# A change to a kernel

A Trainium2 kernel in raw Bass. Each change is traced through the code before it is run; then its result is given, and at the end why.

## The inputs

The reference program's inputs, by name, type and shape:

~~~text
x: float32 [12500, 256]
src: int32 [200000]
dst: int32 [200000]
edge_weight: float32 [200000]
L0_gnn_W: float32 [256, 256]
L0_gnn_b: float32 [256]
L0_gnn_W1: float32 [256, 256]
L0_gnn_b1: float32 [256]
L0_gnn_W2: float32 [256, 256]
L0_gnn_b2: float32 [256]
L0_mix_w_qkv: float32 [256, 768]
L0_mix_b_qkv: float32 [768]
L0_mix_kln_g: float32 [32]
L0_mix_kln_b: float32 [32]
L0_mix_vln_g: float32 [32]
L0_mix_vln_b: float32 [32]
L0_mix_w1: float32 [256, 256]
L0_mix_b1: float32 [256]
L0_mix_w2: float32 [256, 256]
L0_mix_b2: float32 [256]
L0_ffn_gamma: float32 [256]
L0_ffn_beta: float32 [256]
L0_ffn_Wr: float32 [256, 8]
L0_ffn_br: float32 [8]
L0_ffn_W1: float32 [8, 256, 512]
L0_ffn_b1: float32 [8, 512]
L0_ffn_W2: float32 [8, 512, 256]
L0_ffn_b2: float32 [8, 256]
~~~

## The kernel

This version passes the check below. Parts that the changes do not touch are left out, as marked.

~~~python
from contextlib import ExitStack
import concourse.bass as bass
from concourse import mybir
P = 128
N_NODES, D, N_EDGES = 12500, 256, 200000
HEADS, HEADC = 8, 32
N_EXPERTS, HIDDEN = 8, 512
EPS = 1e-5
DC = D // P
HC = HIDDEN // P
BLOCKS = -(-N_NODES // P)
assert BLOCKS % 2 == 0
NODES = BLOCKS * P
# ... lines 14 to 16 left out
STEP_TILES = 16
STEPS = 104
TILES = STEPS * STEP_TILES
# ... lines 20 to 23 left out
DST_BITS = 14
SPARE = 6
assert ((1 << DST_BITS) - NODES) % (SPARE * P) == 0 and NODES < 1 << DST_BITS and SPARE * D <= TILES
GRANULE_BITS = 3
GRANULE = 1 << GRANULE_BITS
LOT = 28
# ... lines 30 to 46 left out
SIDE = LOT // SIDES
# ... lines 48 to 53 left out
TOP = 2
X_UNROLL = 4
PARTS = (70, 28)
assert sum(PARTS) == BLOCKS
PART_FROM = (0, PARTS[0])
LOGIT_BLOCKS = -(-BLOCKS * N_EXPERTS // D)
assert PARTS[0] >= 2 * LOGIT_BLOCKS and LOGIT_BLOCKS % 2 == 0
GROUPS = len(PARTS) * N_EXPERTS
# ... lines 62 to 68 stand in the diff
DOWN = HC * D + D
PLACE_CHUNK = 14
assert all(n % PLACE_CHUNK == 0 for n in PARTS)
BACK = 7
TAIL = 4
BACK_CHUNKS, TAIL_CHUNKS = PARTS[0] // BACK, PARTS[1] // TAIL
assert BACK_CHUNKS * BACK == PARTS[0] and TAIL_CHUNKS * TAIL == PARTS[1] and BACK_CHUNKS % 2 == 0
F32, I32, BF16 = mybir.dt.float32, mybir.dt.int32, mybir.dt.bfloat16
# ... lines 77 to 79 left out
def start_after(eng, sem, count):
    if not isinstance(count, int) or count > 0:
        eng.wait_ge(sem, count)
class Shared:
    pass
def gps_layer(nc, A, out):
    with ExitStack() as whole:
# ... lines 87 to 97 left out
        k.sb = lambda name, shape, dt=F32, ctx=whole: ctx.enter_context(nc.sbuf_tensor(name, shape, dt))
        k.ps = lambda name, shape, ctx: ctx.enter_context(nc.psum_tensor(name, shape, F32))
        k.records, k.granules = [], []
        for r in range(2):
            records = nc.dram_tensor(f"records{r}", [P * TILES // GRANULE, 2 * GRANULE], F32).ap()
            k.granules.append(records)
            k.records.append(records.rearrange("g (r w) -> (g r) w", w=2))
        k.place_dram = nc.dram_tensor("place_dram", [2, LOTS, BLOCKS], BF16).ap()
        k.places_dram = nc.dram_tensor("places_dram", [STEPS, STEP_TILES], I32).ap()
        k.xn_dram = nc.dram_tensor("xn_dram", [NODES + AHEAD * P, D], F32).ap()
# ... lines 108 to 114 stand in the diff
        k.ident = k.sb("ident", [P, P])
        k.ones = k.sb("ones", [P, P])
        k.eps = k.sb("eps", [P, 1])
        k.arena = k.sb("arena", [P, 7 * DC * D])
        parts = iter(range(0, 7 * DC * D, DC * D))
        wide = lambda: k.arena[:, bass.ds(next(parts), DC * D)].rearrange("p (c n) -> p c n", c=DC)
# ... lines 121 to 137 left out
        with ExitStack() as sums:
# ... lines 139 to 146 left out
            def naturals(eng, n, count):
                _, values = nc.values_load_multi_w_load_instructions(
# ... lines 149 to 170 left out
def sort_phases(k, ctx):
# ... lines 172 to 174 left out
    def lent(columns, dt=F32):
        s.taken += columns
        assert s.taken <= BLOCKS * D
        return room[:, s.taken - columns:s.taken].bitcast(dt)
    s.lent = lent
# ... lines 180 to 182 left out
    s.before = lent(LOT * P // 2, BF16).rearrange("p (c e) -> p c e", e=P)
# ... lines 184 to 200 left out
def setup(k, s):
    nc, A = k.nc, k.A
    with ExitStack() as ctx:
        sb = lambda name, shape, dt=F32: k.sb(name, shape, dt, ctx)
        lent = s.lent
# ... lines 206 to 225 left out
        row_i = sb("row_i", [P, 1], I32)
        row = sb("row", [P, 1])
# ... lines 228 to 277 left out
        zero_made, zeroed = k.sem("zero_made"), k.sem("zeroed")
# ... lines 279 to 291 left out
        with nc.Block() as block:
            @block.sync
            def _(sp):
# ... lines 295 to 300 left out
                sp.wait_ge(zero_made, 1)
                for r in range(2):
                    for half in range(2):
# ... lines 304 to 309 stand in the diff
                sp.dma_start(k.xn_dram[NODES:, :].rearrange("(t p) d -> p t d", p=P), pad).then_inc(zeroed, 16)
                sp.wait_ge(rows_cast, 1)
                with nc.allow_non_contiguous_dma(reason="rows of 98 words, two for each lot"):
# ... lines 313 to 316 left out
                sp.wait_ge(places_ready, 1)
                sp.dma_start(k.places_dram, places_i[0:STEPS, :]).then_inc(places_out, 16)
                sp.wait_ge(places_out, 16)
# ... lines 320 to 326 stand in the diff
                    for to, b in ((gcn_b, A["gnn_b"]), (gcn_b1, A["gnn_b1"]), (k.mix_b1, A["mix_b1"])):
                        act.dma_start(to[:, :], col(b)).then_inc(small_in, 16)
                    act.dma_start(bqkv[:, :], A["b_qkv"].rearrange("(a n) -> a n", a=1)).then_inc(small_in, 16)
# ... lines 330 to 343 left out
                with act.Fori(0, LOTS // 4) as i:
                    for r in range(4):
                        act.wait_ge(hist_done, 4 * i + r + 1 + HIST_CREDIT)
                        act.activation(s.counts[0:CNT_ROWS, bass.ds(4 * i + r, 1), :],
                                       ps_cnt[r][0:CNT_ROWS, 0:BLOCKS].unsqueeze(1), ACT.Copy).then_inc(cnt_copied, 1)
                for w, to in enumerate((gcn_WT, k.wqT)):
                    act.wait_ge(wT_ready, w + 1)
                    act.activation(to[:, :, :], psW[:, :, 0:D], ACT.Copy).then_inc(wT_copied, 1)
                act.wait_ge(folded, 1)
                act.activation(k.gcn_w[:, :, :], psO[:, :].rearrange("p (c n) -> p c n", c=DC),
                               ACT.Copy).then_inc(fold_copied, 1)
                act.wait_ge(turned_done, 1)
                act.activation(place_rows[:, :, :],
                               ps_cnt[3][0:LOTS, 0:2 * P].rearrange("p (j b) -> p j b", j=2)[:, :, 0:BLOCKS],
                               ACT.Copy).then_inc(rows_cast, 1)
            @block.gpsimd
            def _(pool):
                pool.iota(iota_i[:, :], pattern=[[1, P]], base=0, channel_multiplier=0).then_inc(iota_made, 1)
                pool.iota(step_tile_i[:, :], pattern=[[1, STEP_TILES]], base=0,
                          channel_multiplier=STEP_TILES).then_inc(iota_made, 1)
                pool.iota(row_i[:, :], pattern=[[0, 1]], base=-2, channel_multiplier=1).then_inc(iota_made, 1)
                pool.iota(granule_i[:, :], pattern=[[1, GROUPS_OUT * P]], base=0, channel_multiplier=0).then_inc(iota_made, 1)
                pool.iota(granule_col_i[:, :], pattern=[[P, GROUPS_OUT]], base=NOWHERE // 2,
                          channel_multiplier=1).then_inc(iota_made, 1)
# ... lines 368 to 375 left out
                pool.affine_select(out=k.ident[:, :], in_=k.ident[:, :], compare_op=ALU.not_equal, fill=1.0,
                                   base=0, pattern=[[-1, P]], channel_multiplier=1).then_inc(diag_made, 1)
                pool.affine_select(out=tri[:, :], in_=tri[:, :], compare_op=ALU.is_gt, fill=0.0,
                                   base=0, pattern=[[1, P]], channel_multiplier=-1).then_inc(diag_made, 1)
                pool.affine_select(out=k.valid[:, :], in_=k.valid[:, :], compare_op=ALU.is_ge, fill=0.0,
                                   base=N_NODES - 1, pattern=[[-P, BLOCKS]],
                                   channel_multiplier=-1).then_inc(diag_made, 1)
                pool.affine_select(out=differ[:, :], in_=differ[:, :], compare_op=ALU.not_equal, fill=1.0,
                                   base=0, pattern=[[-1, P]], channel_multiplier=1).then_inc(diag_made, 1)
                pool.wait_ge(diag_made, 4)
                pool.affine_select(out=differ[:, :], in_=differ[:, :], compare_op=ALU.not_equal, fill=-1.0,
                                   base=1, pattern=[[-1, P]], channel_multiplier=1).then_inc(diag_made, 1)
            @block.vector
            def _(dve):
# ... lines 390 to 410 left out
                dve.tensor_copy(row[:, :], row_i[:, :]).then_inc(const_cast, 1)
# ... lines 412 to 415 left out
                dve.tensor_scalar(is_block[:, :], row[:, :], float(BLOCKS - 2), None, ALU.is_lt).then_inc(const_cast, 1)
                dve.tensor_scalar(s.before[0:CNT_ROWS, :, :],
                                  k.iota_row[0:CNT_ROWS, 0:LOT].unsqueeze(2).to_broadcast([CNT_ROWS, LOT, P]),
                                  row[0:CNT_ROWS, :], None, ALU.is_gt).then_inc(const_cast, 1)
# ... lines 420 to 424 left out
                dve.tensor_scalar(tmp_i, src, P - 1, 14, ALU.bitwise_and, ALU.logical_shift_left).then_inc(piece_done, 1)
                dve.wait_ge(piece_done, 1)
                dve.tensor_copy(s.pieces[:, 0, :], tmp_i).then_inc(piece_done, 1)
                dve.tensor_scalar(block_i, dst, (P - 1) << 7, None, ALU.bitwise_and).then_inc(piece_done, 1)
                dve.wait_ge(piece_done, 3)
                dve.tensor_copy(s.pieces[:, 1, :], block_i).then_inc(piece_done, 1)
                dve.tensor_scalar(tmp_i, dst, P - 1, None, ALU.bitwise_and).then_inc(piece_done, 1)
# ... lines 432 to 442 left out
                dve.tensor_scalar(edges_i[:, :], upto[:, LOTS - 1:LOTS], float(P - 1), None, ALU.add).then_inc(offs, 1)
# ... lines 444 to 447 left out
                dve.tensor_scalar(odd_i[:, :], ahead_i[:, :], GRANULE - 1, None, ALU.bitwise_and).then_inc(offs, 1)
# ... lines 449 to 461 left out
                dve.tensor_scalar(run3_i[:, :], run_i[:, :], float(GRANULE - 1), None, ALU.add).then_inc(offs, 1)
# ... lines 463 to 610 left out
    ctx = ExitStack()
    with ctx:
        sb = lambda name, shape, dt=F32: k.sb(name, shape, dt, ctx)
# ... lines 614 to 627 left out
        lane2 = sb("sort_lane2", [P, LOT, 2], BF16)
# ... lines 629 to 821 left out
def degrees_rows_table(k):
    nc, A = k.nc, k.A
    TRIPS = TILES // P
    GROUP = P // 2
# ... lines 826 to 836 left out
    HIGH, LOW = P // 32, 32
    EW_PIECES = 3
    WIDE = EW_PIECES * HIGH
    HALF_BANK = GROUP // 2
    READY = [BLOCKS * P * j // TILES_USED for j in range(TRIPS)] + [BLOCKS]
    assert TRIPS * P == TILES and HALF_BANK * WIDE <= 512 and HEAD + 1 == LEAD and LEAD + 3 < NORMS <= GROUPS_T + LEAD
    assert all(READY[j + 1] <= NORM * (2 * j + 2 + LEAD) for j in range(TRIPS))
    with ExitStack() as ctx:
        sb = lambda name, shape, dt=F32: k.sb(name, shape, dt, ctx)
        lent = k.acc[:, BLOCKS - 2 * TRIPS:, :].rearrange("p (r g) w -> p r g w", r=2)
# ... lines 847 to 867 left out
        of_block = sb("rows_of_block", [P, 2, BLOCKS])
        at_high = sb("rows_at_high", [P, GROUP, HIGH], BF16)
        at_low = sb("rows_at_low", [P, 2, GROUP, LOW], BF16)
        weighted = sb("rows_weighted", [P, 2, GROUP, EW_PIECES, HIGH], BF16)
# ... lines 872 to 910 left out
        ready = lambda j: range(READY[j], READY[j + 1])
# ... lines 912 to 920 left out
        with nc.Block() as block:
# ... lines 922 to 1214 left out
            def _(pe):
# ... lines 1216 to 1235 left out
                for g in range(GROUPS_T + 2):
                    r = g % 2
                    if g < GROUPS_T:
# ... lines 1239 to 1241 left out
                        for t in range(GROUP):
                            at = t % HALF_BANK * WIDE
# ... lines 1244 to 1266 left out
def gather_and_mix(k):
# ... lines 1268 to 1276 left out
    SLOT = STEP_TILES // 2
    WIDE = P + 1
    with ExitStack() as ctx:
        sb = lambda name, shape, dt=F32: k.sb(name, shape, dt, ctx)
        idx = sb("idx", [P, 2, STEP_TILES], I32)
# ... lines 1282 to 1291 left out
        zeros = sb("zeros2", [P, 512])
# ... lines 1293 to 1325 left out
        two = lambda bank: bank.rearrange("p (c n) -> p c n", c=2)
# ... lines 1327 to 1329 left out
        xl = two(kv[:, :, :, :].rearrange("p u c n -> p (u c n)")[:, 0:2 * D])
        pair_xT = xn[:, :, :].rearrange("p (u h) d -> p u h d", u=2)
        both = range(2)
        got = [k.sem(f"row_in{t}") for t in range(STEP_TILES)]
# ... lines 1334 to 1337 left out
        rows_out, x1_out, consts_in = k.sem("rows_out"), k.sem("x1_out"), k.sem("consts_in")
# ... lines 1339 to 1341 left out
        (idx_done, loci_done, loc_done, ewt_done, gather_held) = (
            k.sem(name) for name in "idx_done loci_done loc_done ewt_done gather_held".split())
# ... lines 1344 to 1346 left out
        (mask_made, kv_step, kvT_done, B_done, B_copied, M_done, mix_ready) = (
            k.sem(name) for name in "mask_made kv_step kvT_done B_done B_copied M_done mix_ready".split())
# ... lines 1349 to 1354 left out
        by_node = lambda a: a.rearrange("(p t) d -> p t d", p=P)
# ... lines 1356 to 1384 left out
        with nc.Block() as block:
            @block.sync
            def _(sp):
# ... lines 1388 to 1393 left out
                with sp.Fori(0, FULL) as j:
                    for q in range(LOOKAHEAD):
                        m = LOOKAHEAD * j + q
                        sp.wait_ge(k_turned, m + 1)
                        sp.dma_start(xn[:, q:q + 1, :],
                                     by_block(k.xn_dram)[:, bass.ds(m + LOOKAHEAD, 1), :]).then_inc(in_xn[q], 16)
# ... lines 1400 to 1405 left out
                def load_turned(i, u):
                    sp.dma_start(pair_xT[:, u, :, :], by_node(k.xT_dram)[:, bass.ds(2 * i, 2), :]).then_inc(in_xT[u], 16)
                def load_skip(i, u):
                    sp.dma_start(skip[:, u, :, :], by_node(k.skip_dram)[:, bass.ds(2 * i, 2), :]).then_inc(in_skip[u], 16)
                def put_x1(i):
# ... lines 1411 to 1417 stand in the diff
                def serve(i, u, more):
                    if more:
# ... lines 1420 to 1431 left out
                sp.wait_ge(rows_out, 16 * PAIRS)
                sp.wait_ge(x1_out, 16 * PAIRS)
            @block.gpsimd
            def _(pool):
# ... lines 1436 to 1440 left out
                def gather_step(n, h):
                    pool.wait_ge(idx_done, n + 1)
                    for t in range(STEP_TILES):
# ... lines 1444 to 1446 left out
                        pool.indirect_dma_start(
                            out=rows[:, t, :], out_offset=None, in_=k.table,
                            in_offset=bass.IndirectOffsetOnAxis(idx[:, h, t:t + 1], 0)).then_inc(got[t], 16)
# ... lines 1450 to 1455 left out
            def _(act):
# ... lines 1457 to 1466 left out
                def deviations(m):
                    act.wait_ge(k_ss, m + 1)
                    start_after(act, k_rs, m)
                    act.activation(sd[:, :], ss[:, :], ACT.Sqrt, bias=k.eps[:, :],
                                   scale=1.0 / HEADC).then_inc(k_sd, 1)
                def aggregated(n, i):
# ... lines 1473 to 1475 left out
                    for h in both:
                        act.activation(h7[:, h:h + 1, :], k.acc[:, bass.ds(2 * i + h, 1), :], ACT.Copy,
                                       scale=k.dinv[:, bass.ds(2 * i + h, 1)]).then_inc(h7_done, 1)
# ... lines 1479 to 1483 left out
                def transposed(i):
                    act.wait_ge(h7T_done, i + 1)
                    start_after(act, gcn_hid, i)
                    act.activation(h7T, ps_T, ACT.Copy).then_inc(h7T_copied, 1)
# ... lines 1488 to 1492 left out
                def deviation(i):
                    act.wait_ge(mv_done, 2 * i + 2)
                    start_after(act, rstd_done, i)
                    act.activation(std[:, :], mv[:, :, 1], ACT.Sqrt, bias=eps2[:, :], scale=1.0 + EPS).then_inc(std_done, 1)
# ... lines 1497 to 1536 left out
            def _(dve):
                dve.memset(eps2[:, :], EPS * EPS).then_inc(eps2_made, 1)
                dve.memset(zeros[:, :], 0.0).then_inc(kv_consts, 1)
                dve.memset(kv[:, :, :, P:], 1.0).then_inc(kv_consts, 1)
                def unpack(h, n):
                    now = k.recs[:, bass.ds(n * STEP_TILES, STEP_TILES), :]
                    dve.tensor_scalar(idx[:, h, :], now[:, :, 0], (1 << DST_BITS) - 1, None,
                                      ALU.bitwise_and).then_inc(idx_done, 1)
                    dve.tensor_scalar(loc_i[:, h, :], now[:, :, 0], DST_BITS, None,
                                      ALU.logical_shift_right).then_inc(loci_done, 1)
# ... lines 1547 to 1549 left out
                def make_pick(h, t):
                    made = dve.tensor_scalar(pick[:, h, t, :], k.iota_row[:, :], loc[:, h, t:t + 1], ewt[:, h, t:t + 1],
# ... lines 1552 to 1554 left out
                def places_of(n):
                    _, places = nc.values_load_multi_w_load_instructions(
# ... lines 1557 to 1661 left out
                def step(n, h, mode, base, q, turn):
# ... lines 1663 to 1670 left out
                    for t in range(STEP_TILES):
                        make_pick(1 - h, t)
                        half, at = t // SLOT, t % SLOT
# ... lines 1674 to 1699 left out
            def _(pe):
# ... lines 1701 to 1786 left out
                def turn_rows(i):
                    pe.wait_ge(xl_done, 2 * i + 2)
                    start_after(pe, lgb_done, i)
                    turn_pair(ps_f, xl).then_inc(f_done, 1)
# ... lines 1791 to 1812 left out
                def step(n, h, mode, base, q, turns):
# ... lines 1814 to 1817 left out
                    for t in range(STEP_TILES):
                        pe.wait_ge(got[t], 16 * (n + 1))
# ... lines 1820 to 1828 left out
                        half, at = t // SLOT, t % SLOT
# ... lines 1830 to 1846 left out
def route(k):
    nc = k.nc
    with ExitStack() as ctx:
        sb = lambda name, shape, dt=F32: k.sb(name, shape, dt, ctx)
# ... lines 1851 to 1858 left out
        free = k.acc[:, LOGIT_BLOCKS:PARTS[0], :].rearrange("p t d -> p (t d)")
        SLOT = 2 * TOP
        halves = range(len(PARTS))
        size = N_EXPERTS * TOP * BLOCKS
        keep, count = (k.arena[:, n * size:(n + 1) * size] for n in range(2))
        def of_part(t, f):
            begin = N_EXPERTS * TOP * PART_FROM[f]
# ... lines 1866 to 1872 left out
        base = sb("base4", [P, GROUPS])
# ... lines 1874 to 1877 left out
        tile_no_i = sb("tile_no_i", [P, X_TILES], I32)
        tile_no = sb("tile_no", [P, X_TILES], BF16)
        lane_no = sb("lane_no", [P, P], BF16)
        tile_of_i = sb("tile_of_i", [P, 2], I32)
        tile_of = sb("tile_of", [P, 2])
# ... lines 1883 to 1923 stand in the diff
        by_row = lambda f, j: of_part(hit, f).rearrange("p e (j b) -> p e j b", j=TOP)[:, :, j, :].rearrange("p e b -> p b e")
        by_group = lambda t, f: t[:, f * N_EXPERTS:(f + 1) * N_EXPERTS].unsqueeze(2).to_broadcast(
# ... lines 1926 to 1932 stand in the diff
            def _(sp):
                for e in range(N_EXPERTS):
# ... lines 1935 to 1939 left out
                        sp.dma_start(b1, k.A["b1"][e].rearrange("(c p) -> p c", p=P)).then_inc(k.weights_in, 16)
            @block.scalar
# ... lines 1942 to 1952 stand in the diff
                for f in halves:
                    pool.memset(of_part(keep, f)[:, :, 1:], 1.0).then_inc(made, 1)
# ... lines 1955 to 1966 stand in the diff
                pool.memset(powers[:, :, :], 0.0).then_inc(powers_made, 1)
                for u in range(X_UNROLL + 1):
                    pool.wait_ge(powers_made, 1 + 2 * u)
                    for h in range(2):
                        pool.affine_select(out=powers[:, h, :], in_=powers[:, h, :], compare_op=ALU.not_equal,
                                           fill=float(GROUPS ** u), base=P * h - u, pattern=[[-X_UNROLL, X_TRIPS]],
                                           channel_multiplier=1).then_inc(powers_made, 1)
            @block.vector
            def _(dve):
                steps = [0]
                def after_last(op):
                    op.then_inc(step, 1)
                    steps[0] += 1
                    dve.wait_ge(step, steps[0])
                after_last(dve.tensor_scalar(rev[:, :], k.iota_row[:, 0:N_EXPERTS], -1.0, float(N_EXPERTS), ALU.mult, ALU.add))
                rev_all = rev[:, :].unsqueeze(1).to_broadcast(shape)
                for j in range(TOP):
# ... lines 1984 to 1987 left out
                    for f in halves:
                        after_last(dve.tensor_tensor(by_row(f, j), of_half(rev_all, f), of_half(per_row(first[:, :]), f), ALU.is_equal))
                        if j + 1 < TOP:
                            after_last(dve.scalar_tensor_tensor(out=of_half(logits, f), in0=by_row(f, j), scalar=LOWEST,
                                                                in1=of_half(logits, f), op0=ALU.mult, op1=ALU.add))
                dve.tensor_tensor(gap[:, :], best[:, 1, :], best[:, 0, :], ALU.subtract).then_inc(gap_done, 1)
# ... lines 1994 to 2002 stand in the diff
                after_last(dve.tensor_scalar(den[:, :], e2[:, :], 1.0, None, ALU.add))
                after_last(dve.reciprocal(k.gate_w[:, 0, :], den[:, :]))
                after_last(dve.tensor_tensor(k.gate_w[:, 1, :], k.gate_w[:, 0, :], e2[:, :], ALU.mult))
# ... lines 2006 to 2008 left out
                after_last(dve.tensor_scalar(total_i[:, 0:E], early, float(P - 1), None, ALU.add))
                after_last(dve.tensor_tensor(total_i[:, E:], total_i[:, 0:E], late, ALU.add))
                after_last(dve.tensor_scalar(tiles_i[:, :], total_i[:, :], 7, None, ALU.arith_shift_right))
                after_last(dve.tensor_copy(tiles[:, :], tiles_i[:, :]))
# ... lines 2013 to 2019 stand in the diff
                for f in halves:
                    after_last(dve.scalar_tensor_tensor(out=base[:, f * E:(f + 1) * E], in0=tile_start[:, 0:E], scalar=float(P),
                                                        in1=ps_n[:, f * E:(f + 1) * E], op0=ALU.mult, op1=ALU.add))
                after_last(dve.tensor_tensor(base[:, E:], base[:, E:], early, ALU.add))
                after_last(dve.tensor_scalar(limit[:, :], tile_end[:, 0:E], float(P), None, ALU.mult))
                after_last(dve.scalar_tensor_tensor(out=beyond[:, :], in0=tile_start[:, E:], scalar=float(P), in1=limit[:, :],
# ... lines 2026 to 2030 left out
                after_last(dve.tensor_tensor(of_part(count, 1), of_part(count, 1), over, ALU.add))
                after_last(dve.tensor_tensor(count, count, hit[:, :], ALU.mult))
                for f in halves:
                    after_last(dve.tensor_reduce(place[:, TOP * PART_FROM[f]:TOP * (PART_FROM[f] + PARTS[f])],
                                                 of_part(count, f).rearrange("p e i -> p i e"), AX.X, ALU.add))
                pos = pos_i
# ... lines 2037 to 2085 stand in the diff
                pe.wait_ge(made, ALL_MADE)
                for f in halves:
                    last = of_part(count, f)[:, :, TOP * PARTS[f] - 1]
                    pe.matmul(ps_n[:, f * N_EXPERTS:(f + 1) * N_EXPERTS], tri[:, :], last, start=True, stop=True)
                    total = pe.matmul(ps_n[:, GROUPS + f * N_EXPERTS:GROUPS + (f + 1) * N_EXPERTS], k.ones[:, :], last,
# ... lines 2091 to 2115 stand in the diff
        sb = lambda name, shape, dt=F32: k.sb(name, shape, dt, ctx)
        spans = iter(range(0, k.arena.shape[1], D))
        def room(slots, columns):
            taken = [next(spans) for _ in range(slots * columns // D)]
# ... lines 2120 to 2123 left out
        Y_RING = 4
# ... lines 2125 to 2128 left out
        idx = sb("idx5", [P, X_UNROLL, 1], I32)
        spot = sb("spot5", [P, Y_RING, 1], I32)
        BACK_ROWS = 1 + TOP
        behind = 2 * BACK_ROWS * BACK
        back = k.acc[:, 0:behind, :].rearrange("p (h r b) d -> p h r b d", h=2, r=BACK_ROWS)
        TAILS = (PARTS[0] - behind) // (TOP * TAIL)
# ... lines 2135 to 2141 stand in the diff
        (idx_done, x_done, xT_copied, up_copied, down_copied, hid_done, gelu_done, down_done, y_done,
         held) = (
            k.sem("tile_" + name) for name in (
                "idx_done x_done xT_copied up_copied down_copied hid_done gelu_done down_done y_done "
                "held").split())
        got = [k.sem(f"xrow_in{u}") for u in range(X_UNROLL)]
        y_out = [k.sem(f"y_out{j}") for j in range(Y_RING)]
# ... lines 2149 to 2182 left out
        with nc.Block() as block:
            @block.sync
            def _(sp):
# ... lines 2186 to 2197 left out
                for j in range(Y_RING):
                    sp.wait_ge(y_out[j], 16 * STORED)
# ... lines 2200 to 2208 left out
                for j in range(Y_RING):
                    sp.wait_ge(y_out[j], 16 * X_TILES // Y_RING)
                for c in range(TAIL_CHUNKS):
                    if c >= TAILS:
                        sp.wait_ge(tail_added, TOP * TAIL * (c - TAILS + 1))
                    at = PARTS[0] + c * TAIL
                    for j in range(TOP):
                        sp.dma_start(tails[:, c % TAILS, j, :, :], y_v[j][:, at:at + TAIL, :]).then_inc(tail_in[c], 16)
                for h in range(2):
                    sp.wait_ge(back_out[h], 16 * BACK * (BACK_CHUNKS // 2))
            @block.gpsimd
            def _(pool):
                def gather(t, u):
# ... lines 2222 to 2229 stand in the diff
                    pool.wait_ge(spots_done, t + 1)
# ... lines 2231 to 2238 stand in the diff
                trips(pool, body)
            @block.scalar
            def _(act):
                def transposed(t, slot):
                    act.wait_ge(x_done, t + 1)
                    start_after(act, hid_done, t - 1)
                    for c in range(DC):
                        act.activation(xT[:, slot, c * P:(c + 1) * P], ps_x[slot][:, c * P:(c + 1) * P], ACT.Identity,
                                       scale=k.gb[:, 0, c:c + 1], bias=k.gb[:, 1, c:c + 1]).then_inc(xT_copied, 1)
# ... lines 2248 to 2258 left out
                for c in range(TAIL_CHUNKS):
                    act.wait_ge(tail_added, TOP * TAIL * (c + 1))
                    for n in range(PARTS[0] + c * TAIL, PARTS[0] + (c + 1) * TAIL):
                        act.dma_start(out_v[:, bass.ds(k.natural(act, n), 1), :], k.acc[:, n:n + 1, :]).then_inc(tail_out, 16)
                act.wait_ge(tail_out, 16 * TAIL * TAIL_CHUNKS)
            @block.vector
            def _(dve):
                for u in range(X_UNROLL):
                    dve.tensor_copy(idx[:, u, :], ids[:, u, 0:1]).then_inc(idx_done, 1)
                dve.wait_ge(k.weights_in, 16 * N_WEIGHTS)
                def finish(t, u, uses):
# ... lines 2270 to 2273 left out
                    dve.tensor_copy(spot[:, u:u + 1, :], ids[:, bass.ds(t + X_UNROLL, 1), 1:2]).then_inc(spots_done, 1)
                def next_indices(t, u):
                    dve.wait_ge(x_done, t + 1)
                    dve.tensor_copy(idx[:, u:u + 1, :], ids[:, bass.ds(t + X_UNROLL, 1), 0:1]).then_inc(idx_done, 1)
                expert = [dve.snap(dve.value_load(k.expert_words[0:1, 0:1]) & (N_EXPERTS - 1))]
                dve.tensor_copy(up_now[:, 0:1, :], k.up_all[:, bass.ds(expert[0], 1), :]).then_inc(up_copied, 1)
                def body(t, u, i):
# ... lines 2281 to 2286 left out
                    dve.tensor_copy(down_now[:, slot:slot + 1, :], k.down_all[:, bass.ds(e[0], 1), :]).then_inc(down_copied, 1)
                    start_after(dve, gelu_done, HC * t)
                    dve.tensor_copy(up_now[:, 1 - slot:2 - slot, :], k.up_all[:, bass.ds(e[1], 1), :]).then_inc(up_copied, 1)
# ... lines 2290 to 2323 left out
            def _(pe):
                def turn(t, u, i):
                    pe.wait_ge(got[u], 16 * (i + 1))
# ... lines 2327 to 2363 left out
def kernel(**inputs):
# ... lines 2365 to 2367 left out
    def padded(a, n, fill):
# ... lines 2369 to 2386 left out
~~~

## The check

Each version is built for the chip and then run in the instruction-level simulator with its race detector on. The run must end, and the outputs must be finite and agree with the reference within bounds. A version can fail by a data race, a semaphore race, a deadlock, NaN or inf, wrong values, a read of memory that it has not written, or a refusal by the build. The simulator fills memory that was never written with NaN and refuses most reads of bytes that still belong to an earlier tile. The race detector takes semaphore waits and drains, with what follows from them, as order. Queue order serves between TensorE's matmuls and transposes, except in the row-tile case below; on another engine it does not order a compute instruction's write after an earlier compute instruction's read, whatever the distance. It also counts as data races, when nothing orders them, two engines on one PSUM bank and 32-partition quadrant, reads included; two matmuls from different row tiles of one tiling mode into one bank and quadrant; and two Pool instructions in which different Q7 cores both read or both write the same 16 partitions, the cores being counted from each operand's start partition. A wait on an engine's compute instruction covers its earlier compute instructions. Most reads of SBUF or PSUM bytes last written under another tensor's name are refused, padding included.

## Change 1, to the kernel above

~~~diff
--- before.py
+++ after.py
@@ -62,7 +62,10 @@
 FIRST_TILES = PARTS[0] * TOP + N_EXPERTS - 1
 SLOT_BITS = 14
 SLOT_ROWS = 1 << SLOT_BITS
-SKIPPED = 1 << 17
+ROW_STEP = 1 << 7
+FIRST_FIELD = 18
+assert P == ROW_STEP and FIRST_FIELD + BLOCKS <= ROW_STEP and P * ROW_STEP == SLOT_ROWS
+assert FIRST_FIELD % SPARE == 0 and (ROW_STEP - FIRST_FIELD - BLOCKS) % SPARE == 0
 X_TILES = -(-(BLOCKS * TOP + N_EXPERTS - 1) // X_UNROLL) * X_UNROLL
 X_TRIPS = X_TILES // X_UNROLL
 UP = DC * HIDDEN + HC
@@ -108,7 +111,7 @@
         k.table = nc.dram_tensor("table", [1 << DST_BITS, D], F32).ap()
         k.skip_dram = nc.dram_tensor("skip_dram", [NODES, D], F32).ap()
         k.xT_dram = nc.dram_tensor("xT_dram", [NODES, D], F32).ap()
-        k.ffn_rows = nc.dram_tensor("ffn_rows", [NODES, D], F32).ap()
+        k.ffn_rows = nc.dram_tensor("ffn_rows", [SLOT_ROWS, D], F32).ap()
         k.x1_rows = nc.dram_tensor("x1_rows", [NODES, D], F32).ap()
         k.y_rows = nc.dram_tensor("y_rows", [TOP * SLOT_ROWS, D], F32).ap()
         k.iota_row = k.sb("iota_row", [P, P])
@@ -304,6 +307,9 @@
                         sp.dma_start(k.records[r].rearrange("(p t) w -> p (t w)", p=P)[:, half * TILES:(half + 1) * TILES],
                                      zero).then_inc(zeroed, 16)
                 spare = zero[:, 0:SPARE * D].rearrange("p (t d) -> p t d", d=D)
+                padded = k.ffn_rows.rearrange("(p t) d -> p t d", p=P)
+                for at in (*range(0, FIRST_FIELD, SPARE), *range(FIRST_FIELD + BLOCKS, ROW_STEP, SPARE)):
+                    sp.dma_start(padded[:, at:at + SPARE, :], spare).then_inc(zeroed, 16)
                 for at in range(NODES, 1 << DST_BITS, SPARE * P):
                     sp.dma_start(k.table[at:at + SPARE * P, :].rearrange("(t p) d -> p t d", p=P), spare).then_inc(zeroed, 16)
                 pad = zero[:, 0:AHEAD * D].rearrange("p (t d) -> p t d", d=D)
@@ -320,7 +326,7 @@
                 sp.dma_start(k.places[:, :], k.places_dram.rearrange("(o b) t -> o (b t)", o=1)).then_inc(places_in, 16)
                 sp.wait_ge(places_in, 16)
                 sp.wait_ge(place_in, 16)
-                sp.wait_ge(zeroed, 80 + 16 * len(range(NODES, 1 << DST_BITS, SPARE * P)))
+                sp.wait_ge(zeroed, 160 + 16 * len(range(NODES, 1 << DST_BITS, SPARE * P)))
             @block.scalar
             def _(act):
                 with nc.allow_non_contiguous_dma(reason="columns of a few hundred words"):
@@ -1411,7 +1417,7 @@
                     sp.dma_start(by_node(k.x1_rows)[:, bass.ds(2 * i, 2), :], k.acc[:, bass.ds(2 * i, 2), :]).then_inc(x1_out, 16)
                 def put_rows(i):
                     sp.wait_ge(xl_done, 2 * i + 2)
-                    sp.dma_start(by_node(k.ffn_rows)[:, bass.ds(2 * i, 2), :], xl).then_inc(rows_out, 16)
+                    sp.dma_start(by_node(k.ffn_rows)[:, bass.ds(2 * i + FIRST_FIELD, 2), :], xl).then_inc(rows_out, 16)
                 for u in both:
                     load_turned(u, u)
                     load_skip(u, u)
@@ -1883,41 +1889,40 @@
         tile_e = sb("tile_e", [P, 2])
         begun = sb("begun4", [P, 2, GROUPS - 1])
         powers = sb("powers4", [P, 2, X_TRIPS])
-        row_i = sb("row4_i", [P, 1], I32)
-        row = sb("row4", [P, 1])
-        entry_i = sb("entry_i", [P, TOP * BLOCKS, 2], I32)
+        FEW = 7
+        code_i = sb("code4_i", [P, BLOCKS // FEW], I32)
+        code = sb("code4", [P, TOP, BLOCKS // FEW])
         pos_i = free[:, 0:TOP * BLOCKS].bitcast(I32)
-        used, second, joint, plain = (free[:, 256 * n:256 * n + X_TILES] for n in range(1, 5))
-        FEW = 7
+        joint = free[:, 256:256 + X_TILES]
+        word = joint.bitcast(I32)
+        of_block, of_choice = (free[:, 256 * n:256 * n + X_TILES].bitcast(I32) for n in range(2, 4))
         SPANS = ((0, FIRST_TILES + FIRST_TILES % 2), (0, X_TILES))
         widest = max(end - start for start, end in SPANS)
         assert all((end - start) % 2 == 0 and end <= X_TILES <= 256 for start, end in SPANS) and all(n % FEW == 0 for n in PARTS)
-        CHUNKS_P = [(f, TOP * PART_FROM[f] + j * PARTS[f] + i) for f in halves for j in range(TOP)
-                    for i in range(0, PARTS[f], FEW)]
+        CHUNKS_P = [(f, TOP * PART_FROM[f] + j * PARTS[f] + i, j, (PART_FROM[f] + i) // FEW) for f in halves
+                    for j in range(TOP) for i in range(0, PARTS[f], FEW)]
         assert BLOCKS * TOP <= 256
         taken = [5 * 256]
         def lent(n):
             begin = taken[0]
             taken[0] += n // 2
             return free[:, begin:begin + n // 2].bitcast(BF16)
-        at_lane, at_lane_row, at_lane_entry = (
-            lent(2 * FEW * P).rearrange("p (m b l) -> p m b l", m=2, b=FEW) for _ in range(3))
+        at_lane, coded = (lent(2 * FEW * P).rearrange("p (m b l) -> p m b l", m=2, b=FEW) for _ in range(2))
         at_tile = lent(2 * FEW * widest).rearrange("p (m b l) -> p m b l", m=2, b=FEW)
-        zeros = lent(X_TILES)
-        entry2, lane2, tile2 = (lent(2 * TOP * BLOCKS).rearrange("p (n two) -> p n two", two=2) for _ in range(3))
+        zeros = lent(512)
+        lane2, tile2 = (lent(2 * TOP * BLOCKS).rearrange("p (n two) -> p n two", two=2) for _ in range(2))
         later = N_EXPERTS * TOP * PARTS[1]
         over = free[:, taken[0]:taken[0] + later].rearrange("p (e i) -> p e i", e=N_EXPERTS)
         assert taken[0] + later <= (PARTS[0] - LOGIT_BLOCKS) * D and len(PARTS) == 2
         ps_n = k.ps("ps4_n", [P, 512], ctx)
-        ps_row = k.ps("ps4_row", [P, 512], ctx)
-        ps_entry = k.ps("ps4_entry", [P, 512], ctx)
+        ps_code = [k.ps(f"ps4_code{c}", [P, 512], ctx) for c in range(-(-FEW // 2))]
         ps_word = k.ps("ps4_word", [P, 512], ctx)
-        of_row, of_entry = ps_row[:, 0:X_TILES], ps_entry[:, 0:X_TILES]
+        of_few = [ps_code[b // 2][:, b % 2 * 256:][:, 0:X_TILES] for b in range(FEW)]
         (step, gap_done, e2_done, tri_made, made, counted, prefix_done, routed, lane_made, tile_made, placed, powers_made,
-         all_placed, zeros_made, entry_weighted, row_weighted, ids_step, tile_counted, words_done, words_kept) = (
+         zeros_made, coded_done, ids_step, tile_counted, words_done, words_kept) = (
             k.sem("route_" + name) for name in (
                 "step gap_done e2_done tri_made made counted prefix_done routed lane_made tile_made placed powers_made "
-                "all_placed zeros_made entry_weighted row_weighted ids_step tile_counted words_done words_kept").split())
+                "zeros_made coded_done ids_step tile_counted words_done words_kept").split())
         shape = [P, BLOCKS, N_EXPERTS]
         per_row = lambda t: t.unsqueeze(2).to_broadcast(shape)
         of_half = lambda t, f: t[:, PART_FROM[f]:PART_FROM[f] + PARTS[f], :]
@@ -1926,7 +1931,8 @@
             [P, N_EXPERTS, TOP * PARTS[f]])
         logits = k.logits
         LOWEST = -3.0e38
-        ALL_MADE = 2 * len(PARTS) + 1 + 2 + TOP * len(PARTS) + 1
+        CODED = 4
+        ALL_MADE = 2 * len(PARTS) + 1 + 2 + 1
         twos = lambda a: a.rearrange("p (n two) -> p n two", two=2)
         with nc.Block() as block:
             @block.sync
@@ -1942,11 +1948,12 @@
             def _(act):
                 act.wait_ge(gap_done, 1)
                 act.activation(e2[:, :], gap[:, :], ACT.Exp).then_inc(e2_done, 1)
-                for n in range(len(CHUNKS_P)):
+                act.wait_ge(routed, CODED)
+                for n, (f, at, j, c) in enumerate(CHUNKS_P):
                     m = n % 2
                     act.wait_ge(lane_made, n + 1)
                     start_after(act, placed, n - 1)
-                    act.activation(at_lane_row[:, m, :, :], at_lane[:, m, :, :], ACT.Copy, scale=row[:, :]).then_inc(row_weighted, 1)
+                    act.activation(coded[:, m, :, :], at_lane[:, m, :, :], ACT.Copy, scale=code[:, j, c:c + 1]).then_inc(coded_done, 1)
             @block.gpsimd
             def _(pool):
                 pool.memset(tri[:, :], 1.0).then_inc(tri_made, 1)
@@ -1955,12 +1962,8 @@
                     pool.memset(of_part(keep, f)[:, :, 0:1], 0.0).then_inc(made, 1)
                 pool.iota(tile_no_i[:, :], pattern=[[1, X_TILES]], base=0, channel_multiplier=0).then_inc(made, 1)
                 pool.iota(tile_of_i[:, :], pattern=[[P, 2]], base=0, channel_multiplier=1).then_inc(made, 1)
-                pool.iota(row_i[:, :], pattern=[[0, 1]], base=1, channel_multiplier=1).then_inc(made, 1)
-                for f in halves:
-                    for j in range(TOP):
-                        begin = TOP * PART_FROM[f] + j * PARTS[f]
-                        pool.iota(entry_i[:, begin:begin + PARTS[f], :], pattern=[[1, PARTS[f]], [0, 2]],
-                                  base=PART_FROM[f] + j * BLOCKS, channel_multiplier=0).then_inc(made, 1)
+                pool.iota(code_i[:, :], pattern=[[FEW * ROW_STEP, BLOCKS // FEW]], base=FIRST_FIELD * ROW_STEP,
+                          channel_multiplier=1).then_inc(made, 1)
                 pool.wait_ge(tri_made, 1)
                 pool.affine_select(out=tri[:, :], in_=tri[:, :], compare_op=ALU.is_gt, fill=0.0,
                                    base=0, pattern=[[1, P]], channel_multiplier=-1).then_inc(made, 1)
@@ -1994,9 +1997,9 @@
                 dve.wait_ge(made, ALL_MADE)
                 dve.tensor_copy(tile_no[:, :], tile_no_i[:, :]).then_inc(routed, 1)
                 dve.tensor_copy(tile_of[:, :], tile_of_i[:, :]).then_inc(routed, 1)
-                dve.tensor_copy(row[:, :], row_i[:, :]).then_inc(routed, 1)
-                dve.tensor_copy(entry2[:, :, :], entry_i[:, :, :]).then_inc(routed, 1)
                 dve.tensor_copy(lane_no[:, :], k.iota_row[:, :]).then_inc(routed, 1)
+                after_last(dve.tensor_scalar(code[:, 0, :].bitcast(I32), code_i[:, :], 16, None, ALU.logical_shift_left))
+                dve.tensor_scalar(code[:, 1, :], code[:, 0, :], -1.0, None, ALU.mult).then_inc(routed, 1)
                 dve.memset(zeros[:, :], 0.0).then_inc(zeros_made, 1)
                 dve.tensor_tensor_scan(count, keep, hit[:, :], 0.0, ALU.mult, ALU.add).then_inc(counted, 1)
                 dve.wait_ge(e2_done, 1)
@@ -2013,7 +2016,7 @@
                 after_last(dve.tensor_tensor(tiles[:, E:], tiles[:, E:], tiles[:, 0:E], ALU.subtract))
                 after_last(dve.tensor_tensor_scan(tile_end[:, :], k.ones[:, 0:GROUPS], tiles[:, :], 0.0, ALU.mult, ALU.add))
                 after_last(dve.tensor_tensor(tile_start[:, :], tile_end[:, :], tiles[:, :], ALU.subtract))
-                dve.wait_ge(routed, 5)
+                dve.wait_ge(routed, 4)
                 for h in range(2):
                     dve.tensor_scalar(begun[:, h, :], tile_start[:, 1:], tile_of[:, h:h + 1], 0.0, ALU.is_le, ALU.add,
                                       accum_out=tile_e[:, h:h + 1]).then_inc(tile_counted, 1)
@@ -2037,49 +2040,44 @@
                 after_last(dve.tensor_scalar(pos, place, -1.0, None, ALU.add))
                 dve.tensor_scalar(lane_i, pos, P - 1, None, ALU.bitwise_and).then_inc(routed, 1)
                 dve.tensor_scalar(tile_i[:, :], pos, 7, None, ALU.logical_shift_right).then_inc(routed, 1)
-                dve.wait_ge(routed, 7)
+                dve.wait_ge(routed, 6)
                 in_two = lambda a: a.unsqueeze(2).to_broadcast([P, TOP * BLOCKS, 2])
                 dve.tensor_copy(lane2[:, :, :], in_two(lane_i)).then_inc(routed, 1)
                 dve.tensor_copy(tile2[:, :, :], in_two(tile_i[:, :])).then_inc(routed, 1)
-                dve.wait_ge(routed, 9)
-                for n, (f, at) in enumerate(CHUNKS_P):
+                dve.wait_ge(routed, 8)
+                for n, (f, at, j, c) in enumerate(CHUNKS_P):
                     m, (start, end) = n % 2, SPANS[f]
                     wide = [P, FEW, P // 2, 2]
                     narrow = [P, FEW, (end - start) // 2, 2]
                     by_lane = lambda t: t[:, m, :, :].rearrange("p b (l two) -> p b l two", two=2)
                     of_entries = lambda t, shape: t[:, at:at + FEW, :].unsqueeze(2).to_broadcast(shape)
-                    start_after(dve, row_weighted, n - 1)
+                    start_after(dve, coded_done, n - 1)
                     dve.tensor_tensor(by_lane(at_lane), twos(lane_no[:, :]).unsqueeze(1).to_broadcast(wide),
                                       of_entries(lane2, wide), ALU.is_equal).then_inc(lane_made, 1)
                     start_after(dve, placed, n - 1)
                     dve.tensor_tensor(at_tile[:, m, :, 0:end - start].rearrange("p b (l two) -> p b l two", two=2),
                                       twos(tile_no[:, start:end]).unsqueeze(1).to_broadcast(narrow),
                                       of_entries(tile2, narrow), ALU.is_equal).then_inc(tile_made, 1)
-                    dve.wait_ge(lane_made, n + 1)
-                    dve.tensor_tensor(by_lane(at_lane_entry), by_lane(at_lane), of_entries(entry2, wide),
-                                      ALU.mult).then_inc(entry_weighted, 1)
                 gather_id, scatter_id = k.ids[:, 0:X_TILES, 0], k.ids[:, X_UNROLL:, 1]
                 dve.memset(k.ids[:, X_TILES:, 0], 0).then_inc(routed, 1)
                 dve.memset(k.ids[:, 0:X_UNROLL, 1], 0).then_inc(routed, 1)
                 dve.wait_ge(words_done, 1)
                 dve.tensor_copy(k.expert_words[0:1, :], ps_word[0:1, 0:X_TRIPS]).then_inc(words_kept, 1)
-                dve.wait_ge(all_placed, 1)
-                dve.tensor_scalar(second, of_entry, float(BLOCKS), None, ALU.is_ge).then_inc(ids_step, 1)
-                dve.tensor_copy(plain, of_entry).then_inc(ids_step, 1)
-                dve.tensor_scalar(used, of_row, 0.5, float(SKIPPED), ALU.is_lt, ALU.mult).then_inc(ids_step, 1)
+                for b in range(FEW):
+                    dve.wait_ge(placed, len(CHUNKS_P))
+                    if b == 0:
+                        after_last(dve.tensor_copy(joint, of_few[b]))
+                    else:
+                        after_last(dve.scalar_tensor_tensor(out=joint, in0=of_few[b], scalar=float(1 << b), in1=joint,
+                                                            op0=ALU.mult, op1=ALU.add))
+                dve.tensor_scalar(gather_id, word, 16 - 7, (P - 1) * ROW_STEP, ALU.logical_shift_right, ALU.bitwise_and).then_inc(ids_step, 1)
+                dve.tensor_scalar(of_block, word, 23, ROW_STEP - 1, ALU.logical_shift_right, ALU.bitwise_and).then_inc(ids_step, 1)
+                dve.tensor_scalar(of_choice, word, 31 - SLOT_BITS, SLOT_ROWS, ALU.logical_shift_right,
+                                  ALU.bitwise_and).then_inc(ids_step, 1)
                 dve.wait_ge(ids_step, 2)
-                dve.scalar_tensor_tensor(out=joint, in0=of_row, scalar=float(BLOCKS), in1=plain, op0=ALU.mult,
-                                         op1=ALU.add).then_inc(ids_step, 1)
+                dve.tensor_tensor(gather_id, gather_id, of_block, ALU.add).then_inc(ids_step, 1)
                 dve.wait_ge(ids_step, 4)
-                dve.scalar_tensor_tensor(out=plain, in0=second, scalar=-float(BLOCKS), in1=joint, op0=ALU.mult,
-                                         op1=ALU.add).then_inc(ids_step, 1)
-                dve.wait_ge(ids_step, 5)
-                dve.tensor_scalar(gather_id, plain, -float(BLOCKS), 0.0, ALU.add, ALU.max).then_inc(ids_step, 1)
-                dve.scalar_tensor_tensor(out=joint, in0=second, scalar=float(SLOT_ROWS), in1=plain, op0=ALU.mult,
-                                         op1=ALU.add).then_inc(ids_step, 1)
-                dve.wait_ge(ids_step, 7)
-                dve.scalar_tensor_tensor(out=scatter_id, in0=joint, scalar=-float(BLOCKS), in1=used, op0=ALU.add,
-                                         op1=ALU.add).then_inc(ids_step, 1)
+                dve.tensor_tensor(scatter_id, gather_id, of_choice, ALU.add).then_inc(ids_step, 1)
             @block.tensor
             def _(pe):
                 pe.wait_ge(counted, 1)
@@ -2091,25 +2089,21 @@
                                       start=True, stop=True)
                 total.then_inc(prefix_done, 1)
                 pe.wait_ge(zeros_made, 1)
-                for bank in (of_row, of_entry):
-                    pe.matmul(bank, zeros[:, 0:P], zeros[:, :], start=True, stop=False, skip_group_check=True)
+                for bank in ps_code:
+                    pe.matmul(bank[:, :], zeros[:, 0:P], zeros[:, :], start=True, stop=False, skip_group_check=True)
                 pe.wait_ge(tile_counted, 2)
                 pe.wait_ge(powers_made, 1 + 2 * (X_UNROLL + 1))
                 for h in range(2):
                     last = pe.matmul(ps_word[0:1, 0:X_TRIPS], tile_e[:, h:h + 1], powers[:, h, :], start=(h == 0), stop=(h == 1))
                 last.then_inc(words_done, 1)
-                for n, (f, at) in enumerate(CHUNKS_P):
+                for n, (f, at, j, c) in enumerate(CHUNKS_P):
                     m, (start, end) = n % 2, SPANS[f]
                     pe.wait_ge(tile_made, n + 1)
-                    for weighted, ready, bank in ((at_lane_row, row_weighted, of_row), (at_lane_entry, entry_weighted, of_entry)):
-                        pe.wait_ge(ready, n + 1)
-                        for b in range(FEW):
-                            last = pe.matmul(bank[:, start:end], weighted[:, m, b, :], at_tile[:, m, b, 0:end - start],
-                                             start=False, stop=False, skip_group_check=True)
+                    pe.wait_ge(coded_done, n + 1)
+                    for b in range(FEW):
+                        last = pe.matmul(of_few[b][:, start:end], coded[:, m, b, :], at_tile[:, m, b, 0:end - start],
+                                         start=False, stop=n + 1 == len(CHUNKS_P), skip_group_check=True)
                     last.then_inc(placed, 1)
-                for bank in (of_row, of_entry):
-                    last = pe.matmul(bank, zeros[:, 0:P], zeros[:, :], start=False, stop=True, skip_group_check=True)
-                last.then_inc(all_placed, 1)
 def experts(k):
     nc, A = k.nc, k.A
     with ExitStack() as ctx:
@@ -2135,7 +2129,8 @@
         tails = k.acc[:, behind:behind + TAILS * TOP * TAIL, :].rearrange("p (h r b) d -> p h r b d", h=TAILS, r=TOP)
         out_v = k.out.rearrange("(t p) d -> p t d", p=P)
         x1_v = k.x1_rows.rearrange("(p t) d -> p t d", p=P)
-        y_v = [k.y_rows[j * SLOT_ROWS:j * SLOT_ROWS + NODES, :].rearrange("(p t) d -> p t d", p=P) for j in range(TOP)]
+        y_v = [k.y_rows[j * SLOT_ROWS:(j + 1) * SLOT_ROWS, :].rearrange("(p t) d -> p t d", p=P)[:, FIRST_FIELD:FIRST_FIELD + BLOCKS, :]
+               for j in range(TOP)]
         ps_x = [k.ps(f"ps5_x{j}", [P, 512], ctx) for j in range(2)]
         ps_h = [k.ps(f"ps5_h{j}", [P, 512], ctx) for j in range(2)]
         ps_y = [k.ps(f"ps5_y{j}", [P, 512], ctx) for j in range(2)]
@@ -2222,8 +2217,7 @@
                     pool.wait_ge(idx_done, t + 1)
                     pool.sem_inc(held, 1)
                     pool.indirect_dma_start(out=xrow[:, u, :], out_offset=None, in_=k.ffn_rows,
-                                            in_offset=bass.IndirectOffsetOnAxis(idx[:, u, 0:1], 0),
-                                            bounds_check=NODES - 1, oob_is_err=False).then_inc(got[u], 16)
+                                            in_offset=bass.IndirectOffsetOnAxis(idx[:, u, 0:1], 0)).then_inc(got[u], 16)
                 def body(t, u, i):
                     if not (isinstance(t, int) and t + 1 + X_UNROLL >= X_TILES):
                         gather(t + 1 + X_UNROLL, (u + 1) % X_UNROLL)
@@ -2231,8 +2225,7 @@
                     pool.wait_ge(y_done, t + 1)
                     pool.sem_inc(held, 1)
                     pool.indirect_dma_start(out=k.y_rows, out_offset=bass.IndirectOffsetOnAxis(spot[:, u, 0:1], 0),
-                                            in_=y[:, u, :], in_offset=None, bounds_check=TOP * SLOT_ROWS - 1,
-                                            oob_is_err=False).then_inc(y_out[u], 16)
+                                            in_=y[:, u, :], in_offset=None).then_inc(y_out[u], 16)
                 for u in range(X_UNROLL):
                     gather(u, u)
                 gather(X_UNROLL, 0)
~~~

### Trace

1. Hunks in order.
- Constants: `SKIPPED` goes; `ROW_STEP` 128, `FIRST_FIELD` 18, two asserts.
- `ffn_rows` grows to 16384 rows.
- Setup: zero DMAs into `padded`, on `zeroed`.
- The `zeroed` wait goes from 80 to 160 plus the table term.
- `put_rows` is offset by 18.
- Route buffers: `code_i`, `code`, `word`, `of_block`, `of_choice`, `coded`, `zeros` of 512, four `ps_code` banks, `of_few`, `coded_done`.
- `CODED` 4, a new `ALL_MADE`.
- ACT waits on `routed`, scales by `code`.
- Pool: one iota replaces five.
- DVE: builds `code`; `routed` waits 4, 6, 8; new decoding of ids.
- PE: zeroes `ps_code`, one matmul per b; `all_placed` goes.
- Experts: new `y_v`; both bounds checks go.

2. Constants. BLOCKS = 98. 18+98 = 116 <= 128; 128·128 = 16384; 18 % 6 = 0; 12 % 6 = 0. The asserts hold. Route PSUM: `ps_n`, four `ps_code`, `ps_word` = 6 printed banks, against 4 before, out of 8. Any banks still held by the outer `sums` scope are left out.

3. Zeroing. `at` takes 0, 6, 12, 116, 122: five DMAs, 80 counts, and 80+80 = 160 matches the new wait. Fields 0..17 and 116..127 are zeroed. `put_rows` writes fields 2i+18, 2i+19, from 18,19 at i=0 to 114,115 at i=48. All 128 fields of every p are written, and row = p·128 + field.

4. `made`. Printed or implied: keep memsets 4, iotas for `tile_no_i`, `tile_of_i`, `code_i` 3, the `tri` select 1, total 8. New `ALL_MADE` = 4+1+2+1 = 8. Old value 4+1+2+4+1 = 12 equals 4 memsets + 2 iotas + `row_i` + 4 entry iotas + `tri`. Removing five and adding one gives 8, which agrees.

5. `routed`. Increments: `tile_no` 1, `tile_of` 2, `lane_no` 3, `code[:,1]` 4, `lane_i` 5, `tile_i` 6, `lane2` 7, `tile2` 8. The waits 4, 6, 8 match. ACT's wait for 4 covers `code[:,1]` and the earlier `code[:,0]`. `code[:,1]` reads `code[:,0]` behind `after_last`.

6. The code word. `code_i[p,c]` = 128·(18+7c) + p, at most 128·109+127 = 14079. Shifted by 16, the fp32 exponent field (bits 23..30) is 18+7c, the top seven mantissa bits are p, the sign is 0. Exponents 18..109 are normal numbers, so no NaN or subnormal. Seven mantissa bits fit bf16 exactly, so `coded` = one-hot × code is exact. Choice j=1 is the negation, with bit 31 set. Where the one-hot is 0, j=1 gives a zero, at worst −0.0, which step 8 follows up.

7. Chunks. Part 0 has 2·10 chunks and part 1 has 2·4, 28 in all. c = (PART_FROM+i)/7 runs 0..9 and 10..13, inside 14 columns. Entry b of a chunk is block 7c+b. The fold multiplies `of_few[b]` by 2^b, so the exponent becomes 18+7c+b = 18+block, at most 115 < 128. The mask `ROW_STEP - 1` therefore suffices.

8. Decoding. Each slot (lane, tile) receives one nonzero term over all chunks and b, so `joint` is that code exactly.
- `word >> 9 & (127·128)`: bits 16..22 land at 7..13, giving p·128.
- `word >> 23 & 127`: the field.
- `word >> 17 & 16384`: bit 31 lands at bit 14.
- Test with p=5, block 10, j=1: gather 640+28 = 668, scatter 17052, which is `y_v[1][5,10]`.
- Could an empty slot carry the sign bit? The bank starts at +0 from the zero matmul, and +0 + (−0) = +0. Even a −0 would address row 16384, field 0, outside `y_v`.
- The int32 adds stay below 2^24 and are exact in the fp32 ALU.

9. PSUM bits. Each bank is zeroed over all 512 columns with `start=True`, 128 partitions, which sets the bits. Both halves of a bank then accumulate with `start=False`. `ps_word`'s `start` touches its own bank only. X_TILES = ceil(203/4)·4 = 204 <= 256, so the halves 0..203 and 256..459 are disjoint. SPANS[0] ends at 148. The chunk matmuls are full 128-row tiles on one queue. Each `of_few[b]` gets its `stop` at n=27.

10. Chunk waits.
- ACT rewrites `coded[m]` at n after `placed >= n-1`, which means chunk n−2 has been read. For n=2 the wait is 1, chunk 0.
- DVE rewrites `at_lane[m]` after `coded_done >= n-1`; ACT is now its only reader. `at_tile` waits on `placed`.
- PE waits on `tile_made` and `coded_done` at n+1.
- The removed `entry_weighted` and `lane_made` waits guarded only `at_lane_entry`.
- `all_placed` is replaced by `placed >= 28`, incremented on the last matmul. Matmuls complete in program order, per the Trainium skill, PSUM — Partial Sum Buffer.
- No cycle: DVE's chunk 0 waits on no `coded_done` or `placed`.

11. DVE tail.
- The `joint` fold is chained by `after_last`, with one PSUM input per instruction. The last wait precedes the three reads of `word`.
- `ids_step` 1, 2, 3; wait 2 covers `gather_id` and `of_block`; the add makes 4; wait 4 covers that add and `of_choice`.
- `joint` at 256..459, `of_block` at 512.., `of_choice` at 768.. lie where `used`, `second`, `joint` lay. All are views of `k.acc`, written before being read. `pos_i` ends at 196.
- The bit operations run int32 to int32, given that `k.ids` is I32; its declaration is left out, but it feeds I32 `idx` and received integer indices before.
- `lent` total falls, three one-hot buffers to two, so the space assert holds.

12. Experts gather without a bounds check. Indices reach at most 127·128+115 = 16371 < 16384. Empty slots and the memset tail give row 0, which step 3 zeroes. The result is a finite y.

13. Experts scatter without a bounds check. Does an empty slot now write? Before, `used` added `SKIPPED` = 131072, beyond `bounds_check` 32767, so empty lanes were dropped. Now an empty slot has scatter id 0, and `y_rows` row 0 is written. Capacity is 204·128 = 26112 slots against 2·12544 = 25088 entries, so 1024 slots are empty on any input. That is eight tiles' worth, so several scatters hold them: the padded last tile of each expert and the unused tiles at the end, which are consecutive.

14. Are those scatters ordered?
- In `body`, Pool waits only on `idx_done` (in `gather`), `spots_done` and `y_done` before each scatter.
- Completion goes to `y_out[u]` over a ring of 4. The wait inside `finish` is left out; its ring shape can at most tie tile t to the scatter four tiles earlier.
- Scatters of tiles t and t+1 use different semaphores and have no printed wait between them. The Trainium skill, DMA: Bandwidth & Descriptors, states that two DMAs from one queue are not ordered.
- Tiles used are at most 203 of 204, and tile 202 or 203 is empty while its neighbour is partly or wholly empty unless it fills exactly. Two neighbouring DMAs thus write row 0 of `y_rows` unordered.
- Within one DMA the index 0 also repeats, up to 128 times, which the same page forbids: indices must be unique and one writer lands.
- The memset `k.ids[:, 0:X_UNROLL, 1]` = 0 is in the passing code; `finish` reads column t+4, so those entries do not show that row 0 was scattered before.
- Row 0 is field 0 and `y_v` starts at field 18, so the values never reach the output.

15. Weighing. The asserts, counts, encoding, PSUM bits and waits close, so wrong values, NaN and deadlock are not expected. The remaining fault is the write-after-write on `y_rows` row 0. It is present on every input because 1024 slots are empty. The passing code already has unordered scatters into `y_rows` at disjoint rows, so the detector must judge by rows actually written; these now coincide. The forecast is a data race in the experts phase, harmless to the values. A pass remains possible if indirect writes are not tracked by row; a build refusal over the PSUM total ranks below both.

Verdict before the run: it fails with a data race (chance of passing: 36 in 100).

### Result

The version failed with a data race.

~~~text
RaceCondition: Single-core race (core 0)
WRITE(y_rows) without proper synchronization with prior op WRITE(y_rows) that updates y_out0 to 816, but this WRITE only waited on y_out0 >= 800 since its last clear or decrement (1856 increments before that are not counted). Both are SDMA packets (numbered per (queue, engine) ring, over the whole run, in the order their producers registered them): prior is packets on SWDGE queue 0 (qPoolDynamic) engines 7,8,9,10,11,12,13,14,15 (#2348 on engine 0); current is packets on SWDGE queue 0 (qPoolDynamic) engines 0,1,2,3,4,5,6,7,8,9,10,11,12,13,14,15 (#2349 on engine 0): the two DMAs spray these byte [cut]
Prior Instruction I-13408 :  PL DMACopy out=[dt.float32@y_rows_set:[[256, 32768], [1, 256]]] in=[dt.float32@arena_set+2560:[[3584, 128], [1, 256]], dt.int32@spot5_set:[[4, 128], [1, 1]], R[Pool_last_index_13406]] queue=qPoolDynamic mode=Copy oob_is_err=True cce_op=AluOpType.bypass single_packet=False ant_dge_precooked=False  update:S[y_out0]+=16
Current Instruction I-13414 :  PL DMACopy out=[dt.float32@y_rows_set:[[256, 32768], [1, 256]]] in=[dt.float32@arena_set+2816:[[3584, 128], [1, 256]], dt.int32@spot5_set+1:[[4, 128], [1, 1]], R[Pool_last_index_13412]] queue=qPoolDynamic mode=Copy oob_is_err=True cce_op=AluOpType.bypass single_packet=False ant_dge_precooked=False  update:S[y_out1]+=16
~~~

## Trying a fix

Step 14 found it: `I-13408` (`y_out0` to 816, tile 200) and `I-13414` (tile 201) both scatter to `y_rows` row 0; the current write waited only for 800. Empty slots need ring-distinct, lane-distinct spare rows, which also ends repeats within one DMA without restoring bounds checks.

~~~diff
--- before.py
+++ after.py
@@ -1892,9 +1892,10 @@
         FEW = 7
         code_i = sb("code4_i", [P, BLOCKS // FEW], I32)
+        vacant_i = sb("vacant4_i", [P, X_TRIPS, X_UNROLL], I32)
         code = sb("code4", [P, TOP, BLOCKS // FEW])
         pos_i = free[:, 0:TOP * BLOCKS].bitcast(I32)
         joint = free[:, 256:256 + X_TILES]
         word = joint.bitcast(I32)
-        of_block, of_choice = (free[:, 256 * n:256 * n + X_TILES].bitcast(I32) for n in range(2, 4))
+        of_block, of_choice, of_vacant = (free[:, 256 * n:256 * n + X_TILES].bitcast(I32) for n in range(2, 5))
         SPANS = ((0, FIRST_TILES + FIRST_TILES % 2), (0, X_TILES))
         widest = max(end - start for start, end in SPANS)
@@ -1933,5 +1934,5 @@
         LOWEST = -3.0e38
         CODED = 4
-        ALL_MADE = 2 * len(PARTS) + 1 + 2 + 1
+        ALL_MADE = 2 * len(PARTS) + 1 + 3 + 1
         twos = lambda a: a.rearrange("p (n two) -> p n two", two=2)
         with nc.Block() as block:
@@ -1963,4 +1964,6 @@
                 pool.iota(tile_no_i[:, :], pattern=[[1, X_TILES]], base=0, channel_multiplier=0).then_inc(made, 1)
                 pool.iota(tile_of_i[:, :], pattern=[[P, 2]], base=0, channel_multiplier=1).then_inc(made, 1)
+                pool.iota(vacant_i[:, :, :], pattern=[[0, X_TRIPS], [1, X_UNROLL]], base=0,
+                          channel_multiplier=ROW_STEP).then_inc(made, 1)
                 pool.iota(code_i[:, :], pattern=[[FEW * ROW_STEP, BLOCKS // FEW]], base=FIRST_FIELD * ROW_STEP,
                           channel_multiplier=1).then_inc(made, 1)
@@ -2075,7 +2078,11 @@
                 dve.tensor_scalar(of_choice, word, 31 - SLOT_BITS, SLOT_ROWS, ALU.logical_shift_right,
                                   ALU.bitwise_and).then_inc(ids_step, 1)
-                dve.wait_ge(ids_step, 2)
+                dve.scalar_tensor_tensor(out=of_vacant, in0=joint, scalar=0.0,
+                                         in1=vacant_i[:, :, :].rearrange("p i u -> p (i u)"),
+                                         op0=ALU.is_equal, op1=ALU.mult).then_inc(ids_step, 1)
+                dve.wait_ge(ids_step, 4)
                 dve.tensor_tensor(gather_id, gather_id, of_block, ALU.add).then_inc(ids_step, 1)
-                dve.wait_ge(ids_step, 4)
+                dve.tensor_tensor(of_choice, of_choice, of_vacant, ALU.add).then_inc(ids_step, 1)
+                dve.wait_ge(ids_step, 6)
                 dve.tensor_tensor(scatter_id, gather_id, of_choice, ALU.add).then_inc(ids_step, 1)
             @block.tensor
~~~

Each empty slot now writes row 128·lane + tile % 4, in fields 0 to 3, which `y_v` skips. Only tiles four apart share a row, and reuse of `y[:, u, :]` likely orders those through `y_out[u]` and `y_done`. `ALL_MADE` becomes 9 and the final `ids_step` wait 6. The new tile takes 816 bytes per partition, less than the removed `entry_i`. Mixed dtypes in the new instruction and an earlier hidden race are the remaining risks. Chance of passing: 84 in 100.

The patched version passed the check.

With the empty lanes of neighbouring scatters on distinct rows, as the printed lines give them, the race is gone; the patched version was not run on a chip. The patch cures the fault for the check without new waits or bounds checks, at the cost of `vacant4_i`. "Only tiles four apart share a row" is too narrow: any multiple of four does. Tile 200, row 0 and the wait in `finish` were inferred. An assert that keeps `X_UNROLL` within `FIRST_FIELD` is worth adding.

## Why change 1 failed

The rule is in the Trainium skill, DMA: Bandwidth & Descriptors: one queue does not order two DMAs' writes. The original kernel has the same waits; `SKIPPED` with `bounds_check` dropped its empty lanes and so kept the written rows disjoint.

On a chip (not run) the writes would be unordered too, but row 0 is field 0 and `y_v` starts at `FIRST_FIELD`, so no printed line carries it to the output.

On a chip. Only the checker objects to this; by the code and the pages no harm to the result on a chip follows (not run).

The trace in hindsight. Steps 13 and 14 decided it, and both hold. Step 14 rested on the left-out wait in `finish`; the message agrees that the order reaches back one turn of the ring. The result settles step 15's doubts: the detector does catch these indirect writes, and the build accepted the PSUM total that step 2 could not form. Step 11 inferred the dtype of `k.ids` from a left-out declaration; the patched version still shifts and masks into it. The second fault named, index 0 repeated within one scatter, is absent from the patched version, where the empty lanes of a tile get rows 128 apart.

To carry over. When a change removes `bounds_check` or the out-of-range sentinel from an indirect scatter, work out which index the empty lanes now carry. Then check whether scatters in flight together share that row, even if nothing reads it.
